# A change to a kernel

A Trainium2 kernel in raw Bass. Each change is traced through the code before it is run; then its result is given, and at the end why.

## The inputs

From the reference program:

~~~python
kernel_name = 'mk_lm_tower_d1_tok_ids1024_r4_bc403d'
~~~

The reference program's inputs, by name, type and shape:

~~~text
x: int32 [32, 256]
L0_tok_spectral_basis: float32 [256, 8]
L0_tok_embed: float32 [256, 128]
L0_tok_ln1_s: float32 [2, 128]
L0_tok_ln1_b: float32 [2, 128]
L0_tok_wq_k: float32 [2, 128, 128]
L0_tok_wq_b: float32 [2, 128]
L0_tok_wk_k: float32 [2, 128, 128]
L0_tok_wk_b: float32 [2, 128]
L0_tok_wv_k: float32 [2, 128, 128]
L0_tok_wv_b: float32 [2, 128]
L0_tok_wo_k: float32 [2, 128, 128]
L0_tok_wo_b: float32 [2, 128]
L0_tok_gate_k: float32 [2, 256, 1]
L0_tok_gate_b: float32 [2, 1]
L0_tok_ln2_s: float32 [2, 128]
L0_tok_ln2_b: float32 [2, 128]
L0_tok_ff1_k: float32 [2, 128, 512]
L0_tok_ff1_b: float32 [2, 512]
L0_tok_ff2_k: float32 [2, 512, 128]
L0_tok_ff2_b: float32 [2, 128]
L0_tok_lnf_s: float32 [128]
L0_tok_lnf_b: float32 [128]
L0_tok_out_k: float32 [128, 256]
L0_tok_out_b: float32 [256]
L0_attn_W_q: float32 [1024, 256]
L0_attn_W_k: float32 [1024, 256]
L0_attn_W_v: float32 [1024, 256]
L0_attn_W_o: float32 [256, 1024]
L0_ffn_w_gate: int32 [768, 256]
L0_ffn_w_up: int32 [768, 256]
L0_ffn_w_down: int32 [256, 768]
~~~

## The kernel

This version passes the check below. Parts that the changes do not touch are left out, as marked.

~~~python
from contextlib import ExitStack
import concourse.bass as bass
from concourse import mybir
F32 = mybir.dt.float32
F32R = mybir.dt.float32r
I32 = mybir.dt.int32
ALU = mybir.AluOpType
ACT = mybir.ActivationFunctionType
AX_X = mybir.AxisListType.X
P = 128
BATCH, SEQ = 32, 256
C = SEQ // P
NB = 2
J = C * NB
TOK = J * P
GROUPS = BATCH // NB
STREAMS = 2
BODIES = GROUPS // STREAMS
D, V, LAYERS, HEADS = 128, 256, 2, 8
HD = D // HEADS
FF = 4 * D
FC = FF // P
EPS_LN, EPS_LN_B, EPS_NORM, EPS = 1e-6, 1e-5, 1e-5, 1e-5
HALF = HEADS // 2
PAIR = 2
BLOCK = PAIR * HD
PAIRS_A = HEADS // PAIR
Q_PARTS = (0, 1, 0)
ROWS = BLOCK * len(Q_PARTS)
FIRST, LAST = -1, BODIES - 1
AFTER = [[2, 6, 7, 7, 8, 8, 8, 9, 9, 9, 11, 12, 12, 14, 14, 15, 15, 15, 19, 19],
# ... lines 32 to 34 left out
RSQRT_SEED = float(0x5F3759DF)
class Signal:
    def __init__(self, sem, base, per_turn, ahead):
        self.sem, self.base, self.per_turn, self.ahead = sem, base, per_turn, ahead
    def at(self, i, k):
        return i * self.per_turn + (self.base + k)
class Semaphores:
    def __init__(self, ctx, nc):
        self.ctx, self.nc, self.live, self.retired = ctx, nc, [], []
    def one(self, name):
        return self.ctx.enter_context(self.nc.semaphore(name))
    def counted(self, name, per_turn, ahead=0, base=1):
        sem, base = self.retired.pop() if self.retired else (self.one(name), base)
        sig = Signal(sem, base, per_turn, ahead)
        self.live.append(sig)
        return sig
    def raise_new(self, eng):
        for sig in self.live:
            if sig.base == 1:
                eng.sem_inc(sig.sem)
    def retire(self, turns):
        self.retired = [(sig.sem, sig.at(turns, sig.ahead)) for sig in self.live]
        self.live = []
class Banks:
    def __init__(self, ring, products):
        self.bank, self.position = {}, {}
        self.occupants = {b: [] for b in range(8)}
        n = 0
        for name, fixed, signal, k, ahead in products:
            b = fixed
            if b is None:
                b = ring[n % len(ring)]
                n += 1
            self.bank[name] = b
            self.position[name] = len(self.occupants[b])
            self.occupants[b].append((signal, k, ahead))
    def last_reads(self, name, i):
        occupants, n = self.occupants[self.bank[name]], self.position[name]
        before = [(sig, k, ahead) for sig, k, ahead in occupants[n:]]
        earlier = [(sig, k, 0) if ahead else (sig, 0, 0) for sig, k, ahead in before] + occupants[:n]
        if i is FIRST:
            earlier = [(sig, k, shift) for sig, k, shift in occupants[:n] if shift == 1]
        elif i is LAST:
            earlier = [read for read in earlier if read[2] <= 0]
        return earlier[-1:]
    def reads_ahead(self):
        last = [[(sig, k, 0) for sig, k, ahead in occupants if ahead][-1:] for occupants in self.occupants.values()]
        return [read for reads in last for read in reads]
def wait(eng, i, needs):
    last = {}
    for sig, k, shift in needs:
        last[sig] = max((shift, k), last.get(sig, (shift, k)))
    for sig, (shift, k) in last.items():
        value = sig.at(i, shift * sig.per_turn + k)
        if not (isinstance(value, int) and value <= sig.base):
            eng.wait_ge(sig.sem, value)
def turns(eng, order, body):
    body(FIRST, [step for step in order if step[-1]])
    with eng.Fori(0, LAST) as i:
        body(i, order)
    body(LAST, [step for step in order if not step[-1]])
def token_tower(nc, semaphores, a, h_rows):
    with ExitStack() as ctx:
        def sb(name, shape, dt=F32):
            return ctx.enter_context(nc.sbuf_tensor(name, shape, dt))
        def each(name, shape, dt=F32):
            return [sb(f"{name}{s}", shape, dt) for s in range(STREAMS)]
        def signals(name, per_turn, ahead=0, base=1):
            return [semaphores.counted(f"{name}{s}", per_turn, ahead, base) for s in range(STREAMS)]
        def sem(name):
            return semaphores.one(name)
# ... lines 106 to 125 left out
        minus_half = sb("minus_half", [P, J])
# ... lines 127 to 137 left out
        kv = each("kv", [P, HEADS, C, NB, 2, HD])
# ... lines 139 to 158 left out
        ps = [ctx.enter_context(nc.psum_tensor(f"ps{n}", [P, 512], F32)) for n in range(8)]
        loaded, loaded_late, zeroed = sem("loaded"), sem("loaded_late"), sem("zeroed")
        prep, shifted, scaled, w_high, ready = sem("prep"), sem("shifted"), sem("scaled"), sem("w_high"), sem("ready")
        passed = sem("passed")
        L = LAYERS
        LN = 2 * L + 1
        idx_in = signals("idx_in", 16, ahead=16)
        emb_in = signals("emb_in", 16 * J, ahead=16 * J, base=0)
        Q_DMAS = 16 * len(Q_PARTS) * HEADS
# ... lines 168 to 180 left out
        NORM = 14
# ... lines 182 to 208 left out
        def norm(s, u, ahead):
            return [("stats", s, u, 0, ahead), ("ln", s, u, 0, ahead), ("low", s, u, 0, ahead)]
        def front(s, l, ahead):
            return norm(s, 2 * l, ahead) + [(step, s, l, n, ahead) for step, n in (
                ("q", 0), ("kv", 0), ("q_low", 0), ("kv", 1), ("conv", 0), ("repeat", 0), ("conv", 1), ("repeat", 1),
                ("turn_v", 0), ("gate", 0),
                ("rows", 0), ("rows", 1), ("rows", 2), ("rows", 3),
                ("gated", 0), ("state", 0), ("state_low", 0))]
        def back(s, l, ahead):
            steps = [("qk", 0), ("qk", 1), ("av", 0), ("qk", 2), ("av", 1), ("qk", 3), ("av", 2), ("av", 3),
                     ("norm", 0), ("chain", 0), ("unit", 0), ("wo", 0)]
            return [(step, s, l, j, ahead) for step, j in steps] + norm(s, 2 * l + 1, ahead) + \
                [(step, s, l, f, ahead) for step, f in [("f1", f) for f in range(FC)] + [("f2", 0)]]
        def head(s, ahead):
            return norm(s, 2 * L, ahead) + [("head", s, 0, 0, ahead)]
        def woven(long, short, after):
            out = []
            for n, step in enumerate(long):
                out.append(step)
                out += [short[k] for k in range(len(short)) if after[k] == n]
            return out
        def next_turn(s):
            stats, ln, low, out = head(s, 0)
            first = front(s, 0, 1)
            return [stats, ln, ("embed", s, 0, 0, 1), low, first[0], out] + first[1:]
# ... lines 234 to 237 left out
        products = []
        for step, s, l, j, ahead in order:
# ... lines 240 to 272 left out
        def bank(*name):
            return ps[banks.bank[name]]
# ... lines 275 to 293 left out
        for to, out, src in ((loads, b_kv[:, :, 0:D], a["wk_b"]), (loads, b_kv[:, :, D:2 * D], a["wv_b"]),
                             (late, b_o[:], a["wo_b"]), (late, b_f2[:], a["ff2_b"])):
# ... lines 296 to 309 left out
        def _(sp):
            semaphores.raise_new(sp)
            for out, src in loads:
                sp.dma_start(out, src).then_inc(loaded, 16)
            for out, src in late:
                sp.dma_start(out, src).then_inc(loaded_late, 16)
            for s in range(STREAMS):
                sp.dma_start(idx[s][:], a["token_ids"][s]).then_inc(idx_in[s].sem, 16)
            sp.wait_ge(zeroed, 1)
            for out, src in gate_loads:
                sp.dma_start(out, src).then_inc(loaded_late, 16)
            def body(i, steps):
                for step, s, l, j, ahead in steps:
                    t = i + ahead
                    if step == "embed":
                        sp.wait_ge(emb_in[s].sem, emb_in[s].at(t, 16 * J))
                        sp.sem_inc(passed)
                        sp.dma_start(idx[s][:], a["token_ids"][t * STREAMS + (STREAMS + s)])\
                            .then_inc(idx_in[s].sem, 16)
                    elif step == "q_low":
                        sp.wait_ge(q_low[s].sem, q_low[s].at(t, l + 1))
                        sp.sem_inc(passed)
                        o = 1 - s
                        used = J * 2 * (l + 1 if s else l)
                        wait(sp, t, [(p_qk[o], used, 0)])
                        sp.sem_inc(passed)
                        for h in range(HEADS):
                            src = slice(HD * h, HD * h + HD)
                            for n, part in enumerate(Q_PARTS):
                                r = BLOCK * n + HD * (h % PAIR)
                                sp.dma_start(q_rows[r:r + HD, h % PAIR, h // PAIR, :].bitcast(F32),
                                             qT[s][src, part, :].bitcast(F32)).then_inc(q_spread[s].sem, 16)
                    elif step == "head":
                        sp.wait_ge(h_made[s].sem, h_made[s].at(t, 2))
                        sp.sem_inc(passed)
                        sp.dma_start(h_rows[t * STREAMS + s], h_out[s][:]).then_inc(h_stored[s].sem, 16)
            turns(sp, order, body)
            for s in range(STREAMS):
                sp.wait_ge(h_stored[s].sem, h_stored[s].at(BODIES, 0))
                sp.wait_ge(idx_in[s].sem, idx_in[s].at(BODIES, 16))
# ... lines 350 to 352 left out
        TAPS = 4
        @block.gpsimd
        def _(pool):
            for l in range(L):
                ins = pool.memset(w_gate[l][:], 0.0)
            ins.then_inc(zeroed, 1)
            pool.memset(ones[:], 1.0)
            pool.memset(minus_half[:], -0.5)
            pool.memset(gk[:], 0.0)
            pool.memset(q_rows[:].bitcast(F32), 0.0).then_inc(zeroed, 1)
            def gather(s):
                for j in range(J):
                    pool.indirect_dma_start(emb[s][:, j, :], None, a["embed"],
                                            bass.IndirectOffsetOnAxis(ap=idx[s][:, j:j + 1], axis=0))\
                        .then_inc(emb_in[s].sem, 16)
            for s in range(STREAMS):
                pool.wait_ge(idx_in[s].sem, idx_in[s].at(0, 16))
                gather(s)
            pool.wait_ge(ready, 1)
            def body(i, steps):
                for step, s, l, j, ahead in steps:
                    t = i + ahead
                    if step == "embed":
                        pool.wait_ge(emb_in[s].sem, emb_in[s].at(t, 16 * J))
                        pool.wait_ge(xn_made[s].sem, xn_made[s].at(t, 0))
                        for c in range(C):
                            ins = pool.tensor_tensor(x[s][:, NB * c:NB * c + NB, :], emb[s][:, NB * c:NB * c + NB, :],
                                                    pos[:, c, :].unsqueeze(1).to_broadcast([P, NB, D]), ALU.add)
                        ins.then_inc(x_step[s].sem, 1)
                    elif step == "stats":
                        pool.wait_ge(ln_step[s].sem, ln_step[s].at(t, 3 * l + 3))
                        pool.tensor_tensor(rstd[s][:], var[s][:], minus_half[:], ALU.pow)\
                            .then_inc(ln_rstd[s].sem, 1)
                    elif step == "ln" and l < 2 * L:
                        pool.wait_ge(xn_made[s].sem, xn_made[s].at(t, J * (l + 1)))
                        bias = (b_f2 if l % 2 else b_o)[:, l // 2, :]
                        pool.tensor_tensor(x[s][:], x[s][:], bias.unsqueeze(1).to_broadcast([P, J, D]),
                                           ALU.add).then_inc(x_step[s].sem, 1)
                    elif step == "f2" and l == 0:
                        pool.wait_ge(idx_in[s].sem, idx_in[s].at(t, 32))
                        pool.wait_ge(x_step[s].sem, x_step[s].at(t, 1))
                        pool.sem_inc(passed)
                        gather(s)
            turns(pool, order, body)
            for s in range(STREAMS):
                pool.wait_ge(emb_in[s].sem, emb_in[s].at(BODIES, 16 * J))
        @block.vector
        def _(dve):
# ... lines 401 to 426 left out
            def body(i, steps):
                for step, s, l, j, ahead in steps:
# ... lines 429 to 471 left out
                        dve.tensor_tensor(v_rows[s][r, j, :], bank("rows", s, l, j)[r, :],
                                          v_rows[s][r, j, :].bitcast(F32), ALU.subtract).then_inc(v_low[s].sem, 1)
# ... lines 474 to 521 left out
                    elif step == "chain":
# ... lines 523 to 531 left out
                        for n in range(3):
# ... lines 533 to 537 left out
                            dve.scalar_tensor_tensor(out=y[s][:], in0=yy[s][:], scalar=1.5, in1=y[s][:],
                                                     op0=ALU.add, op1=ALU.mult).then_inc(g.sem, 1)
                        dve.wait_ge(g.sem, g.at(t, k + 13))
                        dve.tensor_tensor(sq[s][:], bank("av", s, l)[:].rearrange("p (a e) -> p a e", e=HD),
# ... lines 542 to 546 left out
                        dve.tensor_tensor(x[s][:], x[s][:], bank("wo", s, l)[:].rearrange("p (j d) -> p j d", j=J),
                                          ALU.add).then_inc(x_step[s].sem, 1)
# ... lines 549 to 553 left out
                    elif step == "head":
                        wait(dve, t, [(h_stored[s], 0, 0)])
                        for n in range(2):
                            dve.wait_ge(p_head[s].sem, p_head[s].at(t, n + 1))
# ... lines 558 to 563 left out
        def _(act):
            for n, (raw, pair, u) in enumerate(split):
                act.wait_ge(scaled, n + 1)
                act.activation(pair[0][:], raw, ACT.Copy).then_inc(w_high, 1)
            act.wait_ge(shifted, 1)
            for n in range(TAPS):
                act.activation(taps[:].rearrange("p h t -> p (h t)")[:, 512 * n:512 * n + 512], ps[3 + n][:],
                               ACT.Copy).then_inc(w_high, 1)
            act.wait_ge(ready, 1)
            def body(i, steps):
                for step, s, l, j, ahead in steps:
                    t = i + ahead
                    if step == "ln":
                        act.wait_ge(p_xT[s].sem, p_xT[s].at(t, l + 1))
                        act.activation(xT[s][0][:], bank("xT", s, l)[:], ACT.Copy).then_inc(xT_high[s].sem, 1)
                    elif step == "q":
                        act.wait_ge(p_q[s].sem, p_q[s].at(t, l + 1))
                        wait(act, t, [(q_spread[s], Q_DMAS * l, 0)])
                        act.activation(qT[s][:, 0, :], bank("q", s, l)[:], ACT.Identity, bias=b_q[:, l:l + 1])\
                            .then_inc(q_high[s].sem, 1)
                        act.activation(qT_last[s][:], bank("q", s, l)[:, NB * P:J * P], ACT.Identity,
                                       bias=b_q[:, l:l + 1]).then_inc(q_high[s].sem, 1)
                    elif step == "conv":
                        act.wait_ge(p_conv[s].sem, p_conv[s].at(t, 2 * l + j + 1))
                        src = bank("conv", s, l, j)[:].rearrange("p (h j v e) -> p h j v e", h=HALF, j=J, v=2)
                        act.activation(vc[s][:].rearrange("p j (h e) -> p h j e", h=HEADS)[:, HALF * j:HALF * j + HALF],
                                       src[:, :, :, 1, :], ACT.Copy).then_inc(vc_made[s].sem, 1)
                        act.activation(kc[s][:].rearrange("p j (h e) -> p h j e", h=HEADS)[:, HALF * j:HALF * j + HALF],
                                       src[:, :, :, 0, :], ACT.Copy).then_inc(kc_made[s].sem, 1)
                    elif step == "turn_v":
                        act.wait_ge(p_vT[s].sem, p_vT[s].at(t, l + 1))
                        act.activation(vT[s][:], bank("vT", s, l)[:], ACT.Copy).then_inc(vT_made[s].sem, 1)
                    elif step == "repeat":
                        act.wait_ge(vc_made[s].sem, vc_made[s].at(t, 2 * l + j + 1))
                        for g in range(PAIRS_A // 2 * j, PAIRS_A // 2 * j + PAIRS_A // 2):
                            v = vc[s][:, :, BLOCK * g:BLOCK * g + BLOCK].unsqueeze(2)
                            act.activation(v_thrice[s][:, :, g, :, :],
                                           v.to_broadcast([P, J, len(Q_PARTS), BLOCK]), ACT.Copy)\
                                .then_inc(v_repeated[s].sem, 1)
                    elif step == "rows":
                        k = PAIRS_A * l + j + 1
                        act.wait_ge(p_rows[s].sem, p_rows[s].at(t, k))
                        act.activation(v_rows[s][0:ROWS, j, :], bank("rows", s, l, j)[0:ROWS, :], ACT.Copy)\
                            .then_inc(v_high[s].sem, 1)
                    elif step == "norm":
                        act.wait_ge(p_av[s].sem, p_av[s].at(t, J * (l + 1)))
                        act.activation(sq[s][:].rearrange("p a e -> p (a e)"), bank("av", s, l)[:], ACT.Square)\
                            .then_inc(sq_made[s].sem, 1)
                    elif step == "unit":
                        act.wait_ge(p_unit[s].sem, p_unit[s].at(t, l + 1))
                        act.activation(oTn[s][:], bank("unit", s, l)[:], ACT.Copy).then_inc(oTn_made[s].sem, 1)
                    elif step == "f1":
                        act.wait_ge(p_f1[s].sem, p_f1[s].at(t, FC * l + j + 1))
                        act.activation(gl[s][:, j, :], bank("f1", s, l, j)[:], ACT.Gelu_apprx_tanh,
                                       bias=b_f1[:, l, j:j + 1]).then_inc(gl_made[s].sem, 1)
            turns(act, order, body)
        @block.tensor
        def _(pe):
# ... lines 622 to 638 left out
            pe.wait_ge(ready, 1)
            def product(out, lhsT, rhs, start=True, stop=True, **kw):
                pe.matmul(out, lhsT[0], rhs[0], start=start, stop=False, **kw)
                pe.matmul(out, lhsT[0], rhs[1], start=False, stop=False, **kw)
                return pe.matmul(out, lhsT[1], rhs[0], start=False, stop=stop, **kw)
            def body(i, steps):
                def claim(*name, inputs=()):
                    wait(pe, i, [(sig, k, ahead) for sig, k in inputs] + banks.last_reads(name, i))
                    return bank(*name)
                for step, s, l, j, ahead in steps:
# ... lines 649 to 655 left out
                    elif step == "q":
                        out = claim("q", s, l, inputs=[(xT_low[s], 2 * l + 1)])
                        product(out[:], [w[:] for w in w_q[l]], [t[:] for t in xT[s]]).then_inc(p_q[s].sem, 1)
                    elif step == "kv":
                        out = claim("kv", s, l, j)
# ... lines 661 to 695 left out
                    elif step == "state":
# ... lines 697 to 703 left out
                        pe.matmul(out[:, z + w:z + 2 * w], ones[:], gate[s][:, 0:w], start=False, stop=True,
                                  skip_group_check=True).then_inc(p_state[s].sem, 1)
                    elif step == "qk":
                        if j == 0:
# ... lines 708 to 771 left out
                if i is FIRST:
                    wait(pe, 0, banks.reads_ahead())
            turns(pe, order, body)
DM = V
KC = DM // P
AH, DK = 16, 64
PAIRS = AH * DK // P
HID = 768
HC = HID // P
DEQUANT = 1.0 / 127.0
STAGE = 1024
MLP_AFTER = [1, 2, 3, 3, 4, 4, 4, 4, 4, 5, 5, 6, 6, 7, 7, 8, 9, 9, 10]
def attention_and_mlp(nc, semaphores, a, h_rows, out_rows):
    with ExitStack() as ctx:
        def sb(name, shape, dt=F32):
            return ctx.enter_context(nc.sbuf_tensor(name, shape, dt))
        def pair(name, shape):
            return [sb(name + h, shape, F32R) for h in ("_high", "_low")]
        def each(name, shape, dt=F32):
            return [sb(f"{name}{s}", shape, dt) for s in range(STREAMS)]
        def signals(name, per_turn):
            return [semaphores.counted(f"b_{name}{s}", per_turn) for s in range(STREAMS)]
        def sem(name):
            return semaphores.one(name)
        ident = sb("ident_b", [P, P])
        minus_half = sb("minus_half_b", [P, J])
        wv = pair("wv", [P, KC, AH * DK])
        wk = sb("wk", [P, KC, AH * DK])
        wo = pair("wo", [P, PAIRS, DM])
        wq = pair("wq", [P, PAIRS, DM])
        wg = pair("wg", [P, KC, HID])
        wu = pair("wu", [P, KC, HID])
        wd = pair("wd", [P, HC, DM])
        h = each("h", [P, J, DM])
        xn = each("bxn", [P, J, DM])
        xns = [pair(f"xns{s}", [P, J, DM]) for s in range(STREAMS)]
        xT = [pair(f"bxT{s}", [P, KC, TOK]) for s in range(STREAMS)]
        stats = each("bstats", [P, J, 6])
        mv = each("bmv", [P, J, 2])
        var = each("bvar", [P, J])
        rstd = each("brstd", [P, J])
        gram = [pair(f"gram{b}", [P, KC, DM]) for b in range(NB)]
        t1 = sb("t1", [P, KC, AH * DK])
        kvs = pair("kvs", [P, PAIRS, P])
        r = pair("r", [P, PAIRS, DM])
        m = [pair(f"m{b}", [P, KC, DM]) for b in range(NB)]
        silu = sb("silu", [P, 2, TOK])
        hid = sb("hid", [P, 2, TOK])
        hids = pair("hids", [P, 2, TOK])
        ps = [ctx.enter_context(nc.psum_tensor(f"bps{n}", [P, 512], F32)) for n in range(8)]
        ident_in, wk_in, cleared = sem("b_ident_in"), sem("b_wk_in"), sem("b_cleared")
        passed = sem("b_passed")
        scaled, split_high, split_low = sem("b_scaled"), sem("b_split_high"), sem("b_split_low")
        h_in = signals("h_in", 16)
        out_sent = signals("out_sent", 16 * NB)
        h_step = signals("h_step", NB + 2)
        ln_step = signals("ln_step", 6)
        ln_rstd = signals("ln_rstd", 2)
        xn_made = signals("xn_made", 2)
        xn_high = signals("xn_high", 1)
        xn_low = signals("xn_low", 1)
        xT_high = signals("xT_high", 2 * KC)
        xT_low = signals("xT_low", 2 * KC)
        gram_high, gram_low = signals("gram_high", NB), signals("gram_low", NB)
        t1_even, t1_odd = signals("t1_even", 2 * NB), signals("t1_odd", 2 * NB)
        kvs_high, kvs_low = signals("kvs_high", 2 * NB), signals("kvs_low", 2 * NB)
        r_high, r_low = signals("r_high", 4 * NB), signals("r_low", 4 * NB)
        m_high, m_low = signals("m_high", NB), signals("m_low", NB)
        silu_made = signals("silu_made", HC)
        hid_made, hid_high, hid_low = signals("hid_made", HC), signals("hid_high", HC), signals("hid_low", HC)
        p_xT = signals("p_xT", 2 * KC)
        p_gram = signals("p_gram", NB)
        p_t1 = signals("p_t1", 4 * NB)
        p_kv = signals("p_kv", 2 * NB)
        p_r = signals("p_r", 4 * NB)
# ... lines 847 to 864 left out
        products = []
        for step, s, b, ahead in order:
# ... lines 867 to 870 left out
                products.append((("gram", s, b), None, gram_low[s], b + 1, ahead))
            elif step == "t1":
                for n in range(2):
                    products.append((("t1", s, b, n, 0), None, t1_even[s], 2 * b + n + 1, ahead))
                    products.append((("t1", s, b, n, 1), None, t1_odd[s], 2 * b + n + 1, ahead))
            elif step == "kv":
                for n in range(2):
                    products.append((("kv", s, b, n), None, kvs_low[s], 2 * b + n + 1, ahead))
            elif step == "r":
                for n in range(4):
                    products.append((("r", s, b, n), None, r_low[s], 4 * b + n + 1, ahead))
            elif step == "m":
                products.append((("m", s, b), None, m_low[s], b + 1, ahead))
            elif step == "attn":
# ... lines 885 to 891 left out
        banks = Banks(range(6), products)
        def bank(*name):
            return ps[banks.bank[name]]
        stages = [t[:].rearrange("p n t -> p (n t)") for t in (silu, hid, h[1], xn[1])]
        landed = [sem(f"b_landed{n}") for n in range(len(stages))]
        pieces = []
        for w, src, is_int in ((wv, "W_vT", False), (wo, "W_oT", False), (wq, "W_q", False),
                               (wg, "w_gateT", True), (wu, "w_upT", True), (wd, "w_downT", True)):
            K, N = w[0].shape[1], w[0].shape[2]
            per = STAGE // N
            view = a[src].rearrange("(k p) n -> p k n", p=P)
            for k in range(0, K, per):
                pieces.append((w, k, min(per, K - k), N, view, is_int))
        integers = [n for n, piece in enumerate(pieces) if piece[-1]]
        due = {step: [n for n, piece in enumerate(pieces) if piece[0] is w] for step, w in (
            (("t1", 0), wv), (("r", 0), wo), (("m", 0), wq), (("attn", 0), wg), (("t1", 1), wu), (("kv", 1), wd))}
        def stage(n, dt=F32):
            _, _, cnt, N, _, _ = pieces[n]
            t = stages[n % len(stages)][:, 0:cnt * N]
            if dt != F32:
                t = t.bitcast(dt)
            return t.rearrange("p (k n) -> p k n", n=N)
        block = ctx.enter_context(nc.Block())
        @block.sync
        def _(sp):
            sp.dma_start(ident[:], a["ident"]).then_inc(ident_in, 16)
            def load_weights():
                for n, (w, k, cnt, N, view, is_int) in enumerate(pieces):
                    if n >= len(stages):
                        sp.wait_ge(split_low, n - len(stages) + 1)
                    sp.dma_start(stage(n, I32 if is_int else F32), view[:, k:k + cnt, :])\
                        .then_inc(landed[n % len(stages)], 16)
                    if n == len(due["t1", 0]) - 1:
                        sp.dma_start(wk[:], a["W_kT"].rearrange("(k p) n -> p k n", p=P)).then_inc(wk_in, 16)
                sp.wait_ge(split_low, len(pieces))
            def body(i, steps):
                for step, s, b, ahead in steps:
                    t = i + ahead
                    if step == "load":
                        sp.wait_ge(h_step[s].sem, h_step[s].at(t, 0))
                        sp.sem_inc(passed)
                        sp.dma_start(h[s][:], h_rows[t * STREAMS + s]).then_inc(h_in[s].sem, 16)
                        if i is FIRST and s == 0:
                            load_weights()
                    elif step == "add":
                        sp.wait_ge(h_step[s].sem, h_step[s].at(t, NB + 2))
                        sp.sem_inc(passed)
                        for b in range(NB):
                            sp.dma_start(out_rows[t * STREAMS + s, b], xn[s][:, b::NB, :])\
                                .then_inc(out_sent[s].sem, 16)
            turns(sp, order, body)
            for s in range(STREAMS):
                sp.wait_ge(out_sent[s].sem, out_sent[s].at(BODIES, 0))
        @block.gpsimd
        def _(pool):
            pool.memset(minus_half[:], -0.5)
            pool.memset(kvs[0][:].bitcast(F32), 0.0)
            pool.memset(kvs[1][:].bitcast(F32), 0.0).then_inc(cleared, 1)
            def body(i, steps):
                for step, s, b, ahead in steps:
                    t = i + ahead
                    if step == "stats":
                        pool.wait_ge(ln_step[s].sem, ln_step[s].at(t, 3 * b + 3))
                        pool.tensor_tensor(rstd[s][:], var[s][:], minus_half[:], ALU.pow)\
                            .then_inc(ln_rstd[s].sem, 1)
                    elif step == "scale" and b == 0:
                        pool.wait_ge(xn_made[s].sem, xn_made[s].at(t, 1))
                        pool.sem_inc(passed)
                        pool.tensor_scalar(xns[s][0][:], xn[s][:], 1.0, 0.0, ALU.mult, ALU.add)\
                            .then_inc(xn_high[s].sem, 1)
                    elif step == "up":
                        f = b
                        pool.wait_ge(hid_high[s].sem, hid_high[s].at(t, f + 1))
                        pool.tensor_tensor(hids[1][:, f % 2, :], hid[:, f % 2, :], hids[0][:, f % 2, :].bitcast(F32),
                                           ALU.subtract).then_inc(hid_low[s].sem, 1)
            turns(pool, order, body)
        @block.vector
        def _(dve):
            def prepare(numbers):
                for n in numbers:
                    if n in integers:
                        dve.wait_ge(landed[n % len(stages)], 16 * (n // len(stages) + 1))
                        dve.tensor_scalar(stage(n), stage(n, I32), DEQUANT, None, ALU.mult).then_inc(scaled, 1)
                for n in numbers:
                    w, k, cnt = pieces[n][:3]
                    dve.wait_ge(split_high, n + 1)
                    dve.tensor_tensor(w[1][:, k:k + cnt, :], stage(n), w[0][:, k:k + cnt, :].bitcast(F32),
                                      ALU.subtract).then_inc(split_low, 1)
            dve.wait_ge(cleared, 1)
            def body(i, steps):
                for step, s, b, ahead in steps:
                    t = i + ahead
                    if i is FIRST and (step, b) in due:
                        prepare(due[step, b])
                    if step == "stats":
# ... lines 987 to 1024 left out
                            .then_inc(gram_low[s].sem, 1)
                    elif step == "t1":
                        for n in range(2):
                            dve.wait_ge(p_t1[s].sem, p_t1[s].at(t, 4 * b + 2 * n + 2))
                            dve.tensor_copy(t1[:, 1, 512 * n:512 * n + 512], bank("t1", s, b, n, 1)[:])\
                                .then_inc(t1_odd[s].sem, 1)
                    elif step == "kv":
                        for n in range(2):
                            dve.wait_ge(kvs_high[s].sem, kvs_high[s].at(t, 2 * b + n + 1))
                            src = bank("kv", s, b, n)[:].rearrange("p (q d) -> p q d", d=P)
                            for e in range(2):
                                r_, c_ = slice(DK * e, DK * e + DK), slice(DK * e, DK * e + DK)
                                ins = dve.scalar_tensor_tensor(
                                    out=kvs[1][r_, 4 * n:4 * n + 4, c_], in0=src[r_, :, c_], scalar=DK ** -0.5,
                                    in1=kvs[0][r_, 4 * n:4 * n + 4, c_].bitcast(F32), op0=ALU.mult,
                                    op1=ALU.subtract)
                            ins.then_inc(kvs_low[s].sem, 1)
                    elif step == "r":
                        for n in range(4):
                            dve.wait_ge(r_high[s].sem, r_high[s].at(t, 4 * b + n + 1))
                            dve.tensor_tensor(r[1][:, 2 * n:2 * n + 2, :].rearrange("p k n -> p (k n)"),
                                              bank("r", s, b, n)[:],
                                              r[0][:, 2 * n:2 * n + 2, :].rearrange("p k n -> p (k n)").bitcast(F32),
                                              ALU.subtract).then_inc(r_low[s].sem, 1)
                    elif step == "m":
                        dve.wait_ge(m_high[s].sem, m_high[s].at(t, b + 1))
# ... lines 1051 to 1077 left out
        def _(act):
            def prepare(numbers):
                for n in numbers:
                    w, k, cnt = pieces[n][:3]
                    if n in integers:
                        act.wait_ge(scaled, integers.index(n) + 1)
                    else:
                        act.wait_ge(landed[n % len(stages)], 16 * (n // len(stages) + 1))
                    act.activation(w[0][:, k:k + cnt, :], stage(n), ACT.Copy).then_inc(split_high, 1)
            act.wait_ge(cleared, 1)
            def body(i, steps):
                for step, s, b, ahead in steps:
                    t = i + ahead
                    if i is FIRST and (step, b) in due:
                        prepare(due[step, b])
                    if step == "ln":
                        for k in range(KC):
                            act.wait_ge(p_xT[s].sem, p_xT[s].at(t, KC * b + k + 1))
                            act.activation(xT[s][0][:, k, :], bank("xT", s, b, k)[:], ACT.Copy)\
                                .then_inc(xT_high[s].sem, 1)
                    elif step == "gram":
                        act.wait_ge(p_gram[s].sem, p_gram[s].at(t, b + 1))
                        act.activation(gram[b][0][:].rearrange("p k n -> p (k n)"), bank("gram", s, b)[:], ACT.Copy)\
                            .then_inc(gram_high[s].sem, 1)
                    elif step == "t1":
                        for n in range(2):
                            act.wait_ge(p_t1[s].sem, p_t1[s].at(t, 4 * b + 2 * n + 1))
                            act.activation(t1[:, 0, 512 * n:512 * n + 512], bank("t1", s, b, n, 0)[:], ACT.Copy)\
                                .then_inc(t1_even[s].sem, 1)
                    elif step == "kv":
                        for n in range(2):
                            act.wait_ge(p_kv[s].sem, p_kv[s].at(t, 2 * b + n + 1))
                            src = bank("kv", s, b, n)[:].rearrange("p (q d) -> p q d", d=P)
                            for e in range(2):
                                r_, c_ = slice(DK * e, DK * e + DK), slice(DK * e, DK * e + DK)
                                ins = act.activation(kvs[0][r_, 4 * n:4 * n + 4, c_], src[r_, :, c_], ACT.Copy,
                                                     scale=DK ** -0.5)
                            ins.then_inc(kvs_high[s].sem, 1)
                    elif step == "r":
                        for n in range(4):
                            act.wait_ge(p_r[s].sem, p_r[s].at(t, 4 * b + n + 1))
                            act.activation(r[0][:, 2 * n:2 * n + 2, :].rearrange("p k n -> p (k n)"),
                                           bank("r", s, b, n)[:], ACT.Copy).then_inc(r_high[s].sem, 1)
                    elif step == "m":
                        act.wait_ge(p_m[s].sem, p_m[s].at(t, b + 1))
                        act.activation(m[b][0][:].rearrange("p k n -> p (k n)"), bank("m", s, b)[:], ACT.Copy)\
                            .then_inc(m_high[s].sem, 1)
                    elif step == "up":
                        f, o = b, 1 - s
                        act.wait_ge(p_gate[s].sem, p_gate[s].at(t, f + 1))
                        if f < 2:
                            act.wait_ge(hid_made[o].sem, hid_made[o].at(t, HC * s))
                        else:
                            act.wait_ge(hid_made[s].sem, hid_made[s].at(t, f - 1))
                        act.activation(silu[:, f % 2, :], bank("gate", s, f)[:], ACT.Silu)\
                            .then_inc(silu_made[s].sem, 1)
                        act.wait_ge(hid_made[s].sem, hid_made[s].at(t, f + 1))
                        if f < 2:
                            act.wait_ge(p_down[o].sem, p_down[o].at(t, HC * s))
                        else:
                            act.wait_ge(p_down[s].sem, p_down[s].at(t, f - 1))
                        act.activation(hids[0][:, f % 2, :], hid[:, f % 2, :], ACT.Copy)\
                            .then_inc(hid_high[s].sem, 1)
            turns(act, order, body)
        @block.tensor
        def _(pe):
            pe.wait_ge(ident_in, 16)
            pe.wait_ge(cleared, 1)
            def product(out, lhsT, rhs, start=True, stop=True, **kw):
                pe.matmul(out, lhsT[0], rhs[0], start=start, stop=False, **kw)
                pe.matmul(out, lhsT[0], rhs[1], start=False, stop=False, **kw)
                return pe.matmul(out, lhsT[1], rhs[0], start=False, stop=stop, **kw)
            def body(i, steps):
                def claim(*name, inputs=()):
                    wait(pe, i, [*inputs, *banks.last_reads(name, i)])
                    return bank(*name)
                for step, s, b, ahead in steps:
                    t = i + ahead
                    if i is FIRST and step in ("t1", "r", "m") and b == 0:
                        pe.wait_ge(split_low, due[step, b][-1] + 1)
                    if i is FIRST and step == "kv" and b == 0:
                        pe.wait_ge(wk_in, 16)
                    if step == "ln":
                        pe.wait_ge(xn_made[s].sem, xn_made[s].at(t, b + 1))
                        for k in range(KC):
                            out = claim("xT", s, b, k)
                            for j in range(J):
                                ins = pe.transpose(out[:, P * j:P * j + P], xn[s][:, j, P * k:P * k + P], ident[:])
                            ins.then_inc(p_xT[s].sem, 1)
# ... lines 1167 to 1180 left out
                                    ins = product(out[:], [t[:, q, P * k:P * k + P] for t in gram[b]],
                                                  [w[:, q, 512 * n:512 * n + 512] for w in wv],
                                                  start=(q == 0), stop=(q == KC - 1))
                                ins.then_inc(p_t1[s].sem, 1)
                    elif step == "kv":
                        for n in range(2):
                            out = claim("kv", s, b, n, inputs=[(t1_even[s], 2 * b + n + 1, ahead), (t1_odd[s], 2 * b + n + 1, ahead)])
                            for q in range(PAIRS // 2):
                                c = slice(P * (4 * n + q), P * (4 * n + q) + P)
                                for k in range(KC):
                                    ins = pe.matmul(out[:, P * q:P * q + P], t1[:, k, c], wk[:, k, c],
                                                    start=(k == 0), stop=(k == KC - 1))
                            ins.then_inc(p_kv[s].sem, 1)
                    elif step == "r":
                        for n in range(4):
                            out = claim("r", s, b, n, inputs=[(kvs_low[s], 2 * b + n // 2 + 1, ahead)])
                            for q in range(2):
                                ins = product(out[:, DM * q:DM * q + DM], [t[:, 2 * n + q, :] for t in kvs],
                                              [w[:, 2 * n + q, :] for w in wo])
                            ins.then_inc(p_r[s].sem, 1)
                    elif step == "m":
                        out = claim("m", s, b, inputs=[(r_low[s], 4 * b + 1, ahead)])
                        for k in range(KC):
                            for q in range(PAIRS):
                                if k == 0 and q % 2 == 0 and q > 0:
                                    pe.wait_ge(r_low[s].sem, r_low[s].at(t, 4 * b + q // 2 + 1))
# ... lines 1207 to 1237 left out
                if i is FIRST:
                    pe.wait_ge(split_low, len(pieces))
                    wait(pe, 0, banks.reads_ahead())
            turns(pe, order, body)
def layout(t):
# ... lines 1243 to 1260 left out
        "b_q": g["wq_b"].T, "b_f1": g["ff1_b"].reshape(LAYERS, FC, P).transpose(2, 0, 1),
    }
    for k in ("embed", "wq_k", "wk_k", "wv_k", "wo_k", "wk_b", "wv_b", "wo_b", "gate_k", "gate_b", "ff1_k", "ff2_k",
              "ff2_b", "out_k", "out_b"):
        out[k] = g[k]
    at, ff = "L0_attn_", "L0_ffn_"
    out["W_q"] = np.asarray(t[at + "W_q"])
    for k in ("W_k", "W_v", "W_o"):
        out[k + "T"] = np.asarray(t[at + k]).T
    for k in ("w_gate", "w_up", "w_down"):
        out[k + "T"] = np.asarray(t[ff + k]).T
    return {k: np.ascontiguousarray(v) for k, v in out.items()}
def kernel(**inputs):
# ... lines 1274 to 1278 left out
    a = {k[3:]: nc.dram_tensor(k, v.shape, mybir.dt.from_np(v.dtype), kind="ExternalInput").ap()
         for k, v in arrays.items()}
    h_rows = nc.dram_tensor("h_rows", (GROUPS, P, J, V), F32).ap()
    out = nc.dram_tensor("out", (BATCH, SEQ, V), F32, kind="ExternalOutput").ap()
# ... lines 1283 to 1290 left out
~~~

## The check

Each version is built for the chip and then run in the instruction-level simulator with its race detector on. The run must end, and the outputs must be finite and agree with the reference within bounds. A version can fail by a data race, a semaphore race, a deadlock, NaN or inf, wrong values, a read of memory that it has not written, or a refusal by the build. The simulator fills memory that was never written with NaN and refuses most reads of bytes that still belong to an earlier tile. The race detector takes semaphore waits and drains, with what follows from them, as order. Queue order serves between TensorE's matmuls and transposes, except in the row-tile case below; on another engine it does not order a compute instruction's write after an earlier compute instruction's read, whatever the distance. It also counts as data races, when nothing orders them, two engines on one PSUM bank and 32-partition quadrant, reads included; two matmuls from different row tiles of one tiling mode into one bank and quadrant; and two Pool instructions in which different Q7 cores both read or both write the same 16 partitions, the cores being counted from each operand's start partition. A wait on an engine's compute instruction covers its earlier compute instructions. Most reads of SBUF or PSUM bytes last written under another tensor's name are refused, padding included.

## Change 1, to the kernel above

~~~diff
--- before.py
+++ after.py
@@ -797,7 +797,7 @@
         minus_half = sb("minus_half_b", [P, J])
         wv = pair("wv", [P, KC, AH * DK])
         wk = sb("wk", [P, KC, AH * DK])
-        wo = pair("wo", [P, PAIRS, DM])
+        wo = sb("wo", [P, PAIRS, DM])
         wq = pair("wq", [P, PAIRS, DM])
         wg = pair("wg", [P, KC, HID])
         wu = pair("wu", [P, KC, HID])
@@ -812,14 +812,15 @@
         rstd = each("brstd", [P, J])
         gram = [pair(f"gram{b}", [P, KC, DM]) for b in range(NB)]
         t1 = sb("t1", [P, KC, AH * DK])
-        kvs = pair("kvs", [P, PAIRS, P])
+        kvs = sb("kvs", [P, PAIRS, DK])
         r = pair("r", [P, PAIRS, DM])
         m = [pair(f"m{b}", [P, KC, DM]) for b in range(NB)]
         silu = sb("silu", [P, 2, TOK])
         hid = sb("hid", [P, 2, TOK])
         hids = pair("hids", [P, 2, TOK])
         ps = [ctx.enter_context(nc.psum_tensor(f"bps{n}", [P, 512], F32)) for n in range(8)]
-        ident_in, wk_in, cleared = sem("b_ident_in"), sem("b_wk_in"), sem("b_cleared")
+        ident_in, wk_in, wo_in = sem("b_ident_in"), sem("b_wk_in"), sem("b_wo_in")
+        halves = sem("b_halves")
         passed = sem("b_passed")
         scaled, split_high, split_low = sem("b_scaled"), sem("b_split_high"), sem("b_split_low")
         h_in = signals("h_in", 16)
@@ -834,7 +835,7 @@
         xT_low = signals("xT_low", 2 * KC)
         gram_high, gram_low = signals("gram_high", NB), signals("gram_low", NB)
         t1_even, t1_odd = signals("t1_even", 2 * NB), signals("t1_odd", 2 * NB)
-        kvs_high, kvs_low = signals("kvs_high", 2 * NB), signals("kvs_low", 2 * NB)
+        kvs_made = signals("kvs_made", 2 * NB)
         r_high, r_low = signals("r_high", 4 * NB), signals("r_low", 4 * NB)
         m_high, m_low = signals("m_high", NB), signals("m_low", NB)
         silu_made = signals("silu_made", HC)
@@ -875,7 +876,7 @@
                     products.append((("t1", s, b, n, 1), None, t1_odd[s], 2 * b + n + 1, ahead))
             elif step == "kv":
                 for n in range(2):
-                    products.append((("kv", s, b, n), None, kvs_low[s], 2 * b + n + 1, ahead))
+                    products.append((("kv", s, b, n), None, kvs_made[s], 2 * b + n + 1, ahead))
             elif step == "r":
                 for n in range(4):
                     products.append((("r", s, b, n), None, r_low[s], 4 * b + n + 1, ahead))
@@ -895,7 +896,7 @@
         stages = [t[:].rearrange("p n t -> p (n t)") for t in (silu, hid, h[1], xn[1])]
         landed = [sem(f"b_landed{n}") for n in range(len(stages))]
         pieces = []
-        for w, src, is_int in ((wv, "W_vT", False), (wo, "W_oT", False), (wq, "W_q", False),
+        for w, src, is_int in ((wv, "W_vT", False), (wq, "W_q", False),
                                (wg, "w_gateT", True), (wu, "w_upT", True), (wd, "w_downT", True)):
             K, N = w[0].shape[1], w[0].shape[2]
             per = STAGE // N
@@ -904,7 +905,7 @@
                 pieces.append((w, k, min(per, K - k), N, view, is_int))
         integers = [n for n, piece in enumerate(pieces) if piece[-1]]
         due = {step: [n for n, piece in enumerate(pieces) if piece[0] is w] for step, w in (
-            (("t1", 0), wv), (("r", 0), wo), (("m", 0), wq), (("attn", 0), wg), (("t1", 1), wu), (("kv", 1), wd))}
+            (("t1", 0), wv), (("m", 0), wq), (("attn", 0), wg), (("t1", 1), wu), (("kv", 1), wd))}
         def stage(n, dt=F32):
             _, _, cnt, N, _, _ = pieces[n]
             t = stages[n % len(stages)][:, 0:cnt * N]
@@ -923,6 +924,7 @@
                         .then_inc(landed[n % len(stages)], 16)
                     if n == len(due["t1", 0]) - 1:
                         sp.dma_start(wk[:], a["W_kT"].rearrange("(k p) n -> p k n", p=P)).then_inc(wk_in, 16)
+                        sp.dma_start(wo[:], a["W_oT"].rearrange("(q p) n -> p q n", p=P)).then_inc(wo_in, 16)
                 sp.wait_ge(split_low, len(pieces))
             def body(i, steps):
                 for step, s, b, ahead in steps:
@@ -944,9 +946,8 @@
                 sp.wait_ge(out_sent[s].sem, out_sent[s].at(BODIES, 0))
         @block.gpsimd
         def _(pool):
-            pool.memset(minus_half[:], -0.5)
-            pool.memset(kvs[0][:].bitcast(F32), 0.0)
-            pool.memset(kvs[1][:].bitcast(F32), 0.0).then_inc(cleared, 1)
+            pool.memset(minus_half[:], -0.5).then_inc(halves, 1)
+            pool.wait_ge(halves, 1)
             def body(i, steps):
                 for step, s, b, ahead in steps:
                     t = i + ahead
@@ -977,7 +978,6 @@
                     dve.wait_ge(split_high, n + 1)
                     dve.tensor_tensor(w[1][:, k:k + cnt, :], stage(n), w[0][:, k:k + cnt, :].bitcast(F32),
                                       ALU.subtract).then_inc(split_low, 1)
-            dve.wait_ge(cleared, 1)
             def body(i, steps):
                 for step, s, b, ahead in steps:
                     t = i + ahead
@@ -1028,17 +1028,6 @@
                             dve.wait_ge(p_t1[s].sem, p_t1[s].at(t, 4 * b + 2 * n + 2))
                             dve.tensor_copy(t1[:, 1, 512 * n:512 * n + 512], bank("t1", s, b, n, 1)[:])\
                                 .then_inc(t1_odd[s].sem, 1)
-                    elif step == "kv":
-                        for n in range(2):
-                            dve.wait_ge(kvs_high[s].sem, kvs_high[s].at(t, 2 * b + n + 1))
-                            src = bank("kv", s, b, n)[:].rearrange("p (q d) -> p q d", d=P)
-                            for e in range(2):
-                                r_, c_ = slice(DK * e, DK * e + DK), slice(DK * e, DK * e + DK)
-                                ins = dve.scalar_tensor_tensor(
-                                    out=kvs[1][r_, 4 * n:4 * n + 4, c_], in0=src[r_, :, c_], scalar=DK ** -0.5,
-                                    in1=kvs[0][r_, 4 * n:4 * n + 4, c_].bitcast(F32), op0=ALU.mult,
-                                    op1=ALU.subtract)
-                            ins.then_inc(kvs_low[s].sem, 1)
                     elif step == "r":
                         for n in range(4):
                             dve.wait_ge(r_high[s].sem, r_high[s].at(t, 4 * b + n + 1))
@@ -1084,7 +1073,6 @@
                     else:
                         act.wait_ge(landed[n % len(stages)], 16 * (n // len(stages) + 1))
                     act.activation(w[0][:, k:k + cnt, :], stage(n), ACT.Copy).then_inc(split_high, 1)
-            act.wait_ge(cleared, 1)
             def body(i, steps):
                 for step, s, b, ahead in steps:
                     t = i + ahead
@@ -1107,12 +1095,9 @@
                     elif step == "kv":
                         for n in range(2):
                             act.wait_ge(p_kv[s].sem, p_kv[s].at(t, 2 * b + n + 1))
-                            src = bank("kv", s, b, n)[:].rearrange("p (q d) -> p q d", d=P)
-                            for e in range(2):
-                                r_, c_ = slice(DK * e, DK * e + DK), slice(DK * e, DK * e + DK)
-                                ins = act.activation(kvs[0][r_, 4 * n:4 * n + 4, c_], src[r_, :, c_], ACT.Copy,
-                                                     scale=DK ** -0.5)
-                            ins.then_inc(kvs_high[s].sem, 1)
+                            src = bank("kv", s, b, n)[:, 0:4 * DK].rearrange("p (q d) -> p q d", d=DK)
+                            act.activation(kvs[:, 4 * n:4 * n + 4, :], src, ACT.Copy,
+                                           scale=DK ** -0.5).then_inc(kvs_made[s].sem, 1)
                     elif step == "r":
                         for n in range(4):
                             act.wait_ge(p_r[s].sem, p_r[s].at(t, 4 * b + n + 1))
@@ -1142,7 +1127,6 @@
         @block.tensor
         def _(pe):
             pe.wait_ge(ident_in, 16)
-            pe.wait_ge(cleared, 1)
             def product(out, lhsT, rhs, start=True, stop=True, **kw):
                 pe.matmul(out, lhsT[0], rhs[0], start=start, stop=False, **kw)
                 pe.matmul(out, lhsT[0], rhs[1], start=False, stop=False, **kw)
@@ -1153,10 +1137,12 @@
                     return bank(*name)
                 for step, s, b, ahead in steps:
                     t = i + ahead
-                    if i is FIRST and step in ("t1", "r", "m") and b == 0:
+                    if i is FIRST and step in ("t1", "m") and b == 0:
                         pe.wait_ge(split_low, due[step, b][-1] + 1)
                     if i is FIRST and step == "kv" and b == 0:
                         pe.wait_ge(wk_in, 16)
+                    if i is FIRST and step == "r" and b == 0:
+                        pe.wait_ge(wo_in, 16)
                     if step == "ln":
                         pe.wait_ge(xn_made[s].sem, xn_made[s].at(t, b + 1))
                         for k in range(KC):
@@ -1184,20 +1170,29 @@
                                 ins.then_inc(p_t1[s].sem, 1)
                     elif step == "kv":
                         for n in range(2):
-                            out = claim("kv", s, b, n, inputs=[(t1_even[s], 2 * b + n + 1, ahead), (t1_odd[s], 2 * b + n + 1, ahead)])
-                            for q in range(PAIRS // 2):
-                                c = slice(P * (4 * n + q), P * (4 * n + q) + P)
+                            out = claim("kv", s, b, n, inputs=[(t1_even[s], 2 * b + n + 1, ahead),
+                                                               (t1_odd[s], 2 * b + n + 1, ahead)])
+                            for q in range(4):
                                 for k in range(KC):
-                                    ins = pe.matmul(out[:, P * q:P * q + P], t1[:, k, c], wk[:, k, c],
-                                                    start=(k == 0), stop=(k == KC - 1))
+                                    for e in range(2):
+                                        c = slice(P * (4 * n + q) + DK * e, P * (4 * n + q) + DK * e + DK)
+                                        ins = pe.matmul(out[DK * e:DK * e + DK, DK * q:DK * q + DK], t1[:, k, c],
+                                                        wk[:, k, c], start=(k == 0), stop=(k == KC - 1))
                             ins.then_inc(p_kv[s].sem, 1)
                     elif step == "r":
-                        for n in range(4):
-                            out = claim("r", s, b, n, inputs=[(kvs_low[s], 2 * b + n // 2 + 1, ahead)])
-                            for q in range(2):
-                                ins = product(out[:, DM * q:DM * q + DM], [t[:, 2 * n + q, :] for t in kvs],
-                                              [w[:, 2 * n + q, :] for w in wo])
-                            ins.then_inc(p_r[s].sem, 1)
+                        for n in range(2):
+                            outs = [claim("r", s, b, 2 * n + e,
+                                          inputs=[(kvs_made[s], 2 * b + n + 1, ahead)] if e == 0 else [])
+                                    for e in range(2)]
+                            pe.sem_inc(passed)
+                            for g in range(2):
+                                for o in range(2):
+                                    q = 4 * n + 2 * g + o
+                                    for e in range(2):
+                                        rows = slice(DK * e, DK * e + DK)
+                                        ins = pe.matmul(outs[e][DK * o:DK * o + DK, DM * g:DM * g + DM],
+                                                        kvs[rows, q, :], wo[rows, q, :], start=True, stop=True)
+                            ins.then_inc(p_r[s].sem, 2)
                     elif step == "m":
                         out = claim("m", s, b, inputs=[(r_low[s], 4 * b + 1, ahead)])
                         for k in range(KC):
@@ -1264,7 +1259,8 @@
               "ff2_b", "out_k", "out_b"):
         out[k] = g[k]
     at, ff = "L0_attn_", "L0_ffn_"
-    out["W_q"] = np.asarray(t[at + "W_q"])
+    turned = np.arange(AH).reshape(AH // 8, 2, 2, 2).transpose(0, 3, 1, 2).reshape(-1)
+    out["W_q"] = np.asarray(t[at + "W_q"]).reshape(AH, DK, DM)[turned].reshape(AH * DK, DM)
     for k in ("W_k", "W_v", "W_o"):
         out[k + "T"] = np.asarray(t[at + k]).T
     for k in ("w_gate", "w_up", "w_down"):
~~~

### Trace

1. Hunks in order.
- `wo` goes from a high/low pair to one F32 `[P, 8, 256]`.
- `kvs` goes from a pair `[P, 8, 128]` to one F32 `[P, 8, 64]`; `cleared` goes, `wo_in` and `halves` come.
- `kvs_high`/`kvs_low` become `kvs_made`, with 2*NB = 4 per turn.
- The kv product's last reader becomes `kvs_made`.
- `wo` leaves `pieces` and `due`; SP loads it by its own DMA.
- Pool's kvs memsets go; `halves` is raised and awaited by Pool.
- DVE, ACT and PE lose `cleared`; DVE loses its kv branch.
- ACT's kv becomes one activation over columns 0:256.
- PE's kv writes 64x64 blocks; PE's r uses K=64 row halves and two banks per trip, with `then_inc(p_r[s].sem, 2)`.
- `W_q` has its heads permuted.

2. Pieces. STAGE is 1024, so wv gives pieces 0,1 (N=1024, one k each), wq 2,3 (N=256, four k each), wg 4,5, wu 6,7 and wd 8,9. The ten pieces go to stages n % 4. SP waits `split_low` n-3 before piece n: piece 4 waits for 1, piece 9 for 6. `landed` for piece 8 is 16*3 on stage 0, and stage 0 has received pieces 0, 4 and 8. `integers` is [4..9], so ACT waits `scaled` 1..6 for them, and DVE scales in that order. PE waits `split_low` 2 at t1 and 4 at m. The counts agree.

3. Can the shorter list deadlock? SP's piece 4 needs split 0, done at ("t1",0). Piece 5 needs split 1, done there too, pieces 6 and 7 need the splits at ("m",0), and pieces 8 and 9 need those at ("attn",0). DVE and ACT call `prepare` before the branch on `step`, so DVE still prepares wd at ("kv",1) with its kv branch gone. `n == len(due["t1", 0]) - 1` is n == 1, which is reached, so wk and wo are both issued before any wait in the loader. PE's `wait_ge(wo_in, 16)` depends on nothing later. No cycle is visible. The step order itself is in left-out lines and is untouched.

4. Are the stage buffers free before their real use? They are silu, hid, h[1] and xn[1]. SP ends the loader with `wait_ge(split_low, len(pieces))` = 10 before it can load h[1]. PE waits for the same 10 at the end of FIRST. This still covers every piece.

5. `cleared` removed: who needed it? It guarded the zero off-diagonal blocks of kvs. Now `kvs[:, 4n:4n+4, :]` for n = 0, 1 writes all 8x64 columns on all 128 partitions before PE's r. Pool alone reads `minus_half`, and it waits on `halves` 1 after the memset. No reader of unwritten bytes remains here. wo is filled under its own name by a DMA, which PE awaits at the full 16.

6. Semaphore reuse. `counted` pops retired semaphores with their bases. The printed SP block here has no `raise_new`, so running out of retired ones would matter. Two fewer signals are drawn than before, so that risk shrinks. `h_in` and `out_sent`, which DMAs raise, are drawn before the changed line and keep their semaphores. The later signals take different semaphores, but each carries its own base through `at`. Closed.

7. kv on PE. For n=0, q=0, k=0, e=0: stationary `t1[:, 0, 0:64]`, moving `wk[:, 0, 0:64]`, out partitions 0-63, columns 0-63. For e=1: columns 64:128 of both operands, out partitions 64-127, columns 0-63. At k=1 both accumulate. Does the start for e=1 wipe the bits of e=0, whose group is open? The Trainium skill (PSUM) puts the cleared region at the bank times the quadrants written: e=0 touches quadrants 0,1 and e=1 touches 2,3, and it calls groups in different quadrants of one bank independent. So k=1, e=0 adds. The start of q=1 clears bits only after q=0 has finished, and the data stays. For n=1, q=3, e=1, c is 960:1024, inside t1. A builder check tracking groups by bank alone would object, but nothing printed shows that.

8. ACT's kv. It waits `p_kv` 2b+n+1, raised on the last of 16 matmuls, which covers both column halves. It reads columns 0:256 = 4*64, all written. The result kvs[64e+d, q, :] is the head 2q+e block, which is the old diagonal block. Scale DK**-0.5 is kept. ACT is the bank's only reader, matching `kvs_made` in `products`.

9. kvs write after read: ACT's kv of the next b overwrites slots that PE's r read. ACT waits `p_kv` of the new product, and the old `due` sequence puts r of b=0 before kv of b=1. PE order with its in-order completion then covers the old r. Across streams the order is left out, but the same slots were already rewritten under the same wait. No DVE reader remains.

10. r on PE. n=0 claims r products 0 and 1, n=1 claims 2 and 3, the same sequence as in `products`. Consecutive ring positions of 6 are different banks, and each claim's previous occupant is six products back, already issued. Holding two banks therefore waits on nothing of its own. `kvs_made` 2b+n+1 covers q = 4n..4n+3, exactly the slots read.

11. Row tiles. e=0 takes rows 0-63 and e=1 rows 64-127. The only bank for e is `outs[e]`, so no bank sees two row tiles within a trip. On bank reuse the claim waits for the former product's last reader, itself behind that product's completion. Operands both start at 64e, and outputs start at 64*o, positions the TensorE page allows. Columns DM*g to DM*g+256 end at 512, one bank. Every matmul starts and stops alone, so nothing accumulates.

12. `then_inc(p_r[s].sem, 2)`: two trips give 4 per b, 8 per turn, equal to 4*NB. ACT for n=0 waits 4b+1 and passes at 4b+2, after all eight matmuls into both banks; n=1 waits 4b+2. n=2 and n=3 pass at 4b+4. One engine raises it in order, so a wait has one possible satisfying increment. Is 2 legal on a matmul? The Trainium skill's overview says compute semaphores go by 1, and every other printed compute increment is 1. It names no refusal for 2, so a small build risk stays open.

13. Values. `outs[e]` holds, at half o and column block g, head 2(4n+2g+o)+e = 8n+4g+2o+e. ACT and DVE put product 2n+e into r slots 4n+2e+g. The matching wq position is 2*slot+o = 8n+4e+2g+o. `reshape(2,2,2,2)` has axes n,g,o,e, and `transpose(0,3,1,2)` gives n,e,g,o, so position 8n+4e+2g+o holds head 8n+4g+2o+e. Sample n=0,e=1,g=0,o=1: position 5, head 3; q=1, e=1 is head 3. They match. Contraction in m is over these rows, partly in left-out lines. Full F32 operands replace the three-product split, so precision should not drop.

14. Orders lost with DVE's kv branch: DVE no longer waits for ACT at kv. PE takes `t1_even`, `t1_odd` and `r_low` explicitly, and DVE's r waits `r_high`. r[0] is rewritten only after `p_r` of the new b, behind the old m, which needed all old `r_low`. DVE's up branch is left out; nothing printed leans on the removed wait.

15. Weighing. No fault was established. The riskiest new accesses are the K=64 matmuls of r, kept apart by `outs[e]`, with `kvs_made` covering their reads; the head permutation closes by index. Remaining doubts are the increment of 2 and the interleaved groups in one bank, neither with a rule that refuses it. The forecast is a pass.

Verdict before the run: it passes the check (chance of passing: 82 in 100).

### Result

The version passed the check. It also gave the right result on a Trainium2 chip.

## Why change 1 passed

A near version failed with a data race:

~~~text
RaceCondition: Single-core race (core 0)
READ(minus_half_b) without proper synchronization with prior op WRITE(minus_half_b) which is Pool instruction #260, but this READ is only synchronized with Pool instructions through #259.
Prior Instruction I-4870 :  PL Memset out=[dt.float32@minus_half_b_set:[[4, 128], [1, 4]]] mode=Const constant=3204448256 
Current Instruction I-4872 :  PL TensorTensor wait:S[p_wo1]>=20 out=[dt.float32@brstd0_set:[[4, 128], [1, 4]]] in=[dt.float32@bvar0_set:[[4, 128], [1, 4]], dt.float32@minus_half_b_set:[[4, 128], [1, 4]]] op=AluOpType.pow  update:S[p_unit1]++1
~~~

From that version to this one (the hunks that bear on the fault; 4 others are left out):

~~~diff
--- before.py
+++ after.py
@@ -821,4 +821,5 @@
         ps = [ctx.enter_context(nc.psum_tensor(f"bps{n}", [P, 512], F32)) for n in range(8)]
         ident_in, wk_in, wo_in = sem("b_ident_in"), sem("b_wk_in"), sem("b_wo_in")
+        halves = sem("b_halves")
         passed = sem("b_passed")
         scaled, split_high, split_low = sem("b_scaled"), sem("b_split_high"), sem("b_split_low")
@@ -945,5 +947,6 @@
         @block.gpsimd
         def _(pool):
-            pool.memset(minus_half[:], -0.5)
+            pool.memset(minus_half[:], -0.5).then_inc(halves, 1)
+            pool.wait_ge(halves, 1)
             def body(i, steps):
                 for step, s, b, ahead in steps:
~~~

The fragile place is Pool's constant. Before the change, the kvs memset raised `cleared`, and DVE passed `dve.wait_ge(cleared, 1)` before it raised any `ln_step`. Pool's `pow` waits for `ln_step`, so it inherited an order after every earlier Pool memset, that of `minus_half` included.

The change deletes that chain. What replaces it is `pool.memset(minus_half[:], -0.5).then_inc(halves, 1)` followed by `pool.wait_ge(halves, 1)`.

The near version has only the bare memset. Its message names the pair: the Memset I-4870, Pool instruction #260, writes `minus_half_b`, and the TensorTensor I-4872 reads it while synchronized only through #259. Its one wait, `S[p_wo1]>=20`, is likely the `ln_step` wait on a reused semaphore, and it no longer carries #260.

The deciding rule is in the check and the message: on Pool, order needs a semaphore wait or an explicit drain, not queue position. The Trainium skill's GPSIMD page states the stale-read hazard for partitions that a different core wrote. Here both operands cover 128 partitions, with the same cores on the same ones, so harm on a chip is unlikely; no chip run of the near version is shown.

The other new accesses hold too: `outs[e]` keeps the row halves in separate banks, and the `W_q` reordering matches the slots of `r`.

The trace in hindsight. The forecast was right. Step 5 decided it: Pool waits for `halves` before it reads `minus_half`. Step 5 is incomplete about the old `cleared`: besides the zero blocks it also ordered `minus_half` before `pow`, through DVE's wait and `ln_step`, and step 14 looked only at DVE's removed kv branch.

The pass and the chip result settle the doubt of step 12 about an increment of 2 and that of step 7 about interleaved groups in one bank. Step 10's "six products back" rests on left-out product lines, step 9's order across streams on left-out step order, and step 14 on DVE's unprinted branches.

To carry over. When a startup semaphore is removed with the buffer it seemed to guard, list every earlier write on the raising engine that its waits also ordered. A Pool memset read by a later Pool instruction needs a wait that covers it, or an explicit drain between them, to satisfy this race detector.
